# Conditioned token mixing, grouped convolution and expert-gated feed-forward over 32 tiles

A Trainium2 kernel in raw Bass, and a series of changes to it. Each change is traced through the code, then its result is given.

The kernel works on 32 tiles of 128 rows in 34 pipelined steps: four unrolled, thirteen pairs in a hardware loop, and four unrolled again. SP loads each `x` tile into one of two `xt` slots; TensorE mixes it, VectorE adds the row bias into `y32`, and ScalarE and Pool split that into `y_hi` and `y_lo` for three-term matmuls. Pool also copies `xt` in reordered form into `xtp`, which VectorE adds to the up-projection and LoRA result to form `x1s`. `x1s` is moved by DMA into `xq`, convolved, turned, multiplied by the base weights and completed by a gated delta before VectorE adds `x1b` and SP stores the tile. Every order between engines, DMAs and reused buffers or PSUM banks is carried by explicit semaphore counts.

## The inputs

The reference program's inputs, by name, type and shape:

~~~text
x: float32 [128, 32, 512]
cond_128: float32 [128, 128]
fside_S_0: float32 [32]
L0_cond_W0: float32 [128, 128]
L0_cond_b0: float32 [128]
L0_cond_W1: float32 [128, 128]
L0_cond_b1: float32 [128]
L0_cond_W2: float32 [128, 8]
L0_cond_b2: float32 [8]
L0_cond_weight: float32 [8, 32, 32, 1]
L0_cond_bias_k: float32 [8, 32]
L0_ffn_W_up: float32 [512, 512]
L0_ffn_gate_w: float32 [4, 512]
L0_ffn_expert_bias: float32 [4]
L0_ffn_lora_A: float32 [4, 8, 512]
L0_ffn_lora_B: float32 [4, 512, 8]
L1_cond_weight: float32 [32, 8, 9]
L1_cond_c_weight: float32 [32, 128]
L1_ffn_W_base: float32 [512, 512]
L1_ffn_b_base: float32 [512]
L1_ffn_W_gate: float32 [8, 512]
L1_ffn_A: float32 [8, 16, 512]
L1_ffn_B: float32 [8, 512, 16]
~~~

## The kernel

This version passes the check below. Parts that the changes do not touch are left out, as marked.

~~~python
from contextlib import ExitStack
import concourse.bass as bass
from concourse import mybir
ALU = mybir.AluOpType
ACT = mybir.ActivationFunctionType
AX_X = mybir.AxisListType.X
F32 = mybir.dt.float32
F32R = mybir.dt.float32r
U32 = mybir.dt.uint32
P = 128
B = 128
C = 32
H = 512
SPT = P // C
NT = B // SPT
NQ = 4
NM = H // NQ
KC = H // P
E0, R0 = 4, 8
Z0 = E0 * R0
E1, R1 = 8, 16
KATT = 8
TAPS = 9
GROUPS = 4
GC = C // GROUPS
NP = 8
NB = H // NP
PADB = NB + 1
GP = 2
CG = C // GP
WIN = 2 * NP
PADT = TAPS + 2 * (NP - 1)
HALF = H // 2
L0W = H + Z0 + E0
L1W = HALF + P + E1
XQ = 16 * SPT
EARLY = 4 * P
SOON = 5
REST = 3
LOWEST = -3.4028234663852886e38
def adaln_ffn(nc, x, cond, fside, W0, b0, W1, b1, W2, b2, wmix, bias_k, w_up, gate_w,
# ... lines 42 to 44 left out
    rows_dram = nc.dram_tensor("agg_rows", [B * C], F32, kind="Internal").ap()
    mix_dram = nc.dram_tensor("agg_mix", [B, C * C], F32, kind="Internal").ap()
    with ExitStack() as ctx:
        def sb(name, shape, dt=F32):
            return ctx.enter_context(nc.sbuf_tensor(name, shape, dt))
        def sem(name):
            return ctx.enter_context(nc.semaphore(name))
        def bank(name, banks=1):
            return ctx.enter_context(nc.psum_tensor(name, [P, banks, 512], F32))
# ... lines 54 to 146 left out
        in_wk, mixb_done, mixb_ready, mixb_out, mix_in = (sem("in_wk"), sem("mixb_done"), sem("mixb_ready"),
                                                          sem("mixb_out"), sem("mix_in"))
        mix_zero, xtp_done = sem("mix_zero"), sem("xtp_done")
        lb_done, x1_done, x1b_done = sem("lb_done"), sem("x1_done"), sem("x1b_done")
        xqhi_done, xqlo_done, ct_done = sem("xqhi_done"), sem("xqlo_done"), sem("ct_done")
        conv_done, c32_done, chi_done, clo_done = sem("conv_done"), sem("c32_done"), sem("chi_done"), sem("clo_done")
        c32b_done = sem("c32b_done")
        base_done, gate1_step, m81_ready, e2_ready, hw_done = (sem("base_done"), sem("gate1_step"), sem("m81_ready"),
                                                               sem("e2_ready"), sem("hw_done"))
        zhi_done, slots_ready = sem("zhi_done"), sem("slots_ready")
        ht_done, hthi_done, htlo_done = sem("ht_done"), sem("hthi_done"), sem("htlo_done")
        delta_done, out_done = sem("delta_done"), sem("out_done")
        fills = []
        def up_columns(w, q):
            return w[:, :, 0:H].rearrange("p k (j q m) -> p q k j m", j=2, q=NQ)[:, q]
        for q in range(NQ):
            fills.append(((in_up[q * 2 // NQ], 32), [wup_raw[:, q, k * P:(k + 1) * P] for k in range(KC)], KC, NM,
                          up_columns(up_hi, q), up_columns(up_lo, q)))
        ga = [ga_raw[:, k * P:(k + 1) * P] for k in range(KC)]
        fills.append(((in_small0, 64), ga, KC, Z0 + E0, up_hi[:, :, H:L0W], up_lo[:, :, H:L0W]))
        LB_FILL = len(fills)
# ... lines 168 to 180 left out
        NF = len(fills)
# ... lines 182 to 190 left out
        def fill_bank(n, parts=P):
            _, _, cnt, width, hi, _ = fills[n]
            v = bank_of[n][0:parts, 0:cnt * width].rearrange("p (k d) -> p k d", k=cnt)
            if n == LB_FILL or n < NQ:
                v = v.rearrange("p k (j m) -> p k j m", j=2)
            elif len(hi.shape) == 4:
                v = v.rearrange("p (j k) d -> p j k d", j=2)
            return v
        def lora_columns(w):
            return w.rearrange("p (j q m) -> p q j m", j=2, q=NQ)
        def once(tile):
            return not isinstance(tile, int) or 0 <= tile < NT
        def soon(tile):
            return isinstance(tile, int) and tile < SOON
        def after(eng, sem, count):
            if not isinstance(count, int) or count > 0:
                eng.wait_ge(sem, count)
        FIRST, LAST = 4, NT - 2
        STEPS = NT + 2
        def iterate(eng, body):
            for i in range(FIRST):
                body(i, i % 2)
            with eng.Fori(FIRST // 2, LAST // 2) as pair:
                body(pair * 2, 0)
                body(pair * 2 + 1, 1)
            for i in range(LAST, STEPS):
                body(i, i % 2)
        def pair_count(i, par, off):
            return (i + (off - (par + off) % 2)) * 8 + 16
        def chunk_major(c, gp):
            return c[:].rearrange("m k (b g o) -> m g b k o", b=SPT, g=GP)[:, gp]
        def turned(gp):
            return ps_ct[:, 0, gp * HALF:(gp + 1) * HALF].rearrange("m (b k o) -> m b k o", b=SPT, k=KC)
        def conv_columns(w):
            return w[:].rearrange("k g b (p o) -> k (b p) g o", p=NP)
        def conv_turns():
            return ps_mix[:, 0].rearrange("k (s g o) -> k s g o", s=WIN, g=GP)
        def columns_of(x):
            return x.rearrange("p (m j r) -> p j r m", j=2, r=NQ)
        def shifted(j):
            return x1s[:, NQ:NP, 0:NB] if j == 0 else x1s[:, 0:NQ, 1:PADB]
        ps_of = (ps_conv, ps_mix)
        def mix_columns(half):
            return mix_b[:, :, half * C // 2:(half + 1) * C // 2].rearrange("b i o -> b o i")
        def move_x(eng, gp, b):
            eng.dma_start(xq[:, gp, b], x1s[b * C + gp * CG:b * C + (gp + 1) * CG]).then_inc(xq_in[gp], 16)
        block = ctx.enter_context(nc.Block())
        @block.sync
        def _(sp):
            def load_x(t, par):
                sp.dma_start(xt[:, par], x_rows[bass.ds(t * P, P), :]).then_inc(x_in[par], 16)
            def load_base(half):
                k2 = slice(half * KC // 2, (half + 1) * KC // 2)
                sp.dma_start(wbase_raw[:, k2], w_base.rearrange("(k p) h -> p k h", p=P)[:, k2])\
                    .then_inc(in_base[half], 16)
# ... lines 246 to 269 left out
            sp.dma_start(g1_raw[:], w_gate).then_inc(in_gate, 16)
            sp.dma_start(ebias_s[:], ebias.partition_broadcast(P)).then_inc(in_rows, 16)
            for g in range(GP):
                sp.dma_start(fside_s[:, g:g + 1], fside.rearrange("(g o a) -> g o a", g=GP, a=1)[g].unsqueeze(0)
                             .to_broadcast([NP, CG, 1])).then_inc(in_fside, 16)
            sp.dma_start(a1_raw[:], a1.rearrange("e r d -> (e r) d")).then_inc(in_a1, 16)
            sp.dma_start(bbase_s[:], b_base.partition_broadcast(P)).then_inc(in_rows, 16)
            def body(i, par):
                if once(i):
                    if not isinstance(i, int) or i + 2 < NT:
                        if isinstance(i, int) and i == 0:
                            sp.wait_ge(xtp_done, 1)
                        sp.wait_ge(ylo_done, i + 1)
                        load_x(i + 2, par)
                    sp.wait_ge(x1_done, 2 * (i + 1))
                    for gp in range(GP):
                        for b in range(SPT // 2 + gp):
                            move_x(sp, gp, b)
                if isinstance(i, int) and i < REST:
                    part = (B * C - EARLY) // REST
                    cols = slice(EARLY + i * part, B * C if i == REST - 1 else EARLY + (i + 1) * part)
                    sp.dma_start(rows[:, cols], rows_dram[cols].partition_broadcast(P)).then_inc(rows_in[1], 16)
                if isinstance(i, int) and i == 1:
                    sp.wait_ge(mixb_ready, 2)
                    sp.dma_start(mix_dram, mix_b[:].rearrange("b i o -> b (i o)")).then_inc(mixb_out, 16)
                if isinstance(i, int) and i in (2, 3):
                    if i == 2:
                        sp.wait_ge(mixb_out, 16)
                        sp.wait_ge(mix_zero, 1)
                    for s in range((i - 2) * SPT // 2, (i - 1) * SPT // 2):
                        rows_s = slice(s * C, (s + 1) * C)
                        sp.dma_start(mix_all[rows_s, :, rows_s],
                                     mix_dram.rearrange("(t s) (i o) -> s i t o", s=SPT, o=C)[s]).then_inc(mix_in, 16)
                if once(i - 2):
                    sp.wait_ge(out_done, (i - 1) * 2)
                    sp.dma_start(out_rows[bass.ds((i - 2) * P, P), :], ot[:, par]).then_inc(stored[par], 16)
            iterate(sp, body)
            for par in range(2):
                sp.wait_ge(stored[par], 16 * (NT // 2))
        @block.gpsimd
        def _(pool):
            pool.memset(ident[:], 0.0).then_inc(ident_zero, 1)
            pool.wait_ge(ident_zero, 1)
            pool.affine_select(out=ident[:], in_=ident[:], compare_op=ALU.not_equal, fill=1.0, base=0,
                               pattern=[[-1, P]], channel_multiplier=1).then_inc(ident_ready, 1)
            pool.dma_start(ga_raw[0:Z0], lora_a.rearrange("e r h -> (e r) h")).then_inc(in_small0, 16)
            pool.dma_start(ga_raw[Z0:Z0 + E0], gate_w).then_inc(in_small0, 16)
            for j in range(2):
# ... lines 318 to 320 left out
            pool.iota(iota8[:], [[1, E1]], base=0, channel_multiplier=0,
                      allow_small_or_imprecise_dtypes=True).then_inc(consts_ready, 1)
            pool.iota(iota_e[:], [[1, E0], [0, R0]], base=0, channel_multiplier=0,
                      allow_small_or_imprecise_dtypes=True).then_inc(consts_ready, 1)
            pool.memset(x1s[:], 0.0).then_inc(consts_ready, 1)
            pool.memset(mix_all[:], 0.0).then_inc(mix_zero, 1)
            def make_prod(t):
                after(pool, gsum_done, t * 2)
                pool.tensor_tensor(prod[:], wmix_t[:], att_b[:, bass.ds(t, 1), :].to_broadcast([P, C, KATT]),
                                   ALU.mult).then_inc(prod_done, 1)
            def order_x(t, par):
                pool.tensor_copy(xtp[:, par].rearrange("p (j r m) -> p j r m", j=2, r=NQ), columns_of(xt[:, par]))\
                    .then_inc(xtp_done, 1)
            pool.wait_ge(in_small0, 64)
            for n in range(3):
# ... lines 336 to 343 left out
            def order_rows(to, w, done):
                for half in range(2):
                    cols = slice(half * HALF, (half + 1) * HALF)
                    cp = pool.tensor_copy(to[:, cols].rearrange("d (a k m) -> d a k m", a=2, k=NQ),
                                          w[:, cols].rearrange("d (m k a) -> d a k m", a=2, k=NQ))
                cp.then_inc(done, 1)
            pool.wait_ge(in_base[0], 16)
            for dc in range(KC // 2):
                order_rows(base_p[:, dc], wbase_raw[:, dc], basep_ready)
            pool.wait_ge(y32_done, 1)
            pool.wait_ge(yhi_done, 1)
            pool.tensor_tensor(y_lo[:], y32[:], y_hi[:], ALU.subtract).then_inc(ylo_done, 1)
            pool.wait_ge(in_base[1], 16)
            for dc in range(KC // 2, KC):
                order_rows(base_p[:, dc], wbase_raw[:, dc], basep_ready)
            make_prod(2)
            pool.wait_ge(x_in[0], 16)
            order_x(0, 0)
            pool.wait_ge(in_a1, 16)
            order_rows(a1_p, a1_raw, a1p_ready)
            pool.wait_ge(in_gate, 16)
            order_rows(g1_p, g1_raw, g1p_ready)
            pool.wait_ge(in_b1, 16)
            pool.tensor_copy(b1m_t[:], b1m_raw[:].rearrange("m e q r -> m q e r")).then_inc(b1_copied, 1)
            def body(i, par):
                if once(i - 1):
                    for gp in range(GP):
                        pool.wait_ge(xqhi_done, 2 * i - 1 + gp)
                        pool.wait_ge(xq_in[gp], i * XQ)
                        pool.tensor_tensor(xq_lo[:, gp], xq[:, gp], xq_hi[:, gp], ALU.subtract)\
                            .then_inc(xqlo_done, 1)
                    if isinstance(i, int) and i == 1:
                        pool.wait_ge(in_rows, 32)
                    if once(i + 1):
                        pool.wait_ge(x_in[1 - par], (i + par) * 8 + 16)
                    pool.wait_ge(x1_done, 2 * i)
                    after(pool, out_done, (i - 2) * 2)
                    for j in range(2):
                        pool.tensor_tensor(columns_of(x1b[:, 1 - par])[:, j], shifted(j), columns_of(bbase_s[:])[:, j],
                                           ALU.add).then_inc(x1b_done, 1)
                if isinstance(i, int) and i + 3 < SOON:
                    make_prod(i + 3)
                if once(i + 1):
                    if not once(i - 1):
                        pool.wait_ge(x_in[1 - par], 16)
                    order_x(i + 1, 1 - par)
                if once(i + 1):
                    pool.wait_ge(y32_done, i + 2)
                    pool.wait_ge(yhi_done, i + 2)
                    pool.tensor_tensor(y_lo[:], y32[:], y_hi[:], ALU.subtract).then_inc(ylo_done, 1)
            iterate(pool, body)
        @block.scalar
        def _(act):
# ... lines 397 to 410 left out
            def high_part(n):
                act.wait_ge(fill_done, n + 1)
                if n == LB_FILL:
                    v = fill_bank(n, 3 * Z0)
                    act.activation(lora_columns(lb_w[0:2 * Z0]), v[0:2 * Z0], ACT.Copy).then_inc(fill_hi, 1)
                    act.activation(lora_columns(lb_tmp[2 * Z0:]), v[2 * Z0:], ACT.Copy).then_inc(fill_hi, 1)
                else:
                    act.activation(fills[n][4], fill_bank(n), ACT.Copy).then_inc(fill_hi, 1)
            def x_high(i, gp):
                act.wait_ge(xq_in[gp], i * XQ)
                after(act, conv_done, 2 * i - 3 + gp)
                act.activation(xq_hi[:, gp], xq[:, gp], ACT.Copy).then_inc(xqhi_done, 1)
            def z_high(t):
                act.wait_ge(zt_done, t + 1)
                act.activation(zT[:], ps_turn[0:3 * Z0, 0, 0:P], ACT.Copy).then_inc(zhi_done, 1)
            def conv_out(t):
                act.wait_ge(conv_done, 2 * t + 1)
                after(act, ct_done, 2 * t - 1)
                for b in range(SPT):
                    cols = slice(b * NB, (b + 1) * NB)
                    act.activation(c32[:, 0, cols], ps_of[0][:, 0, cols], ACT.Identity,
                                   bias=biasT[:, 0, bass.ds(t * SPT + b, 1)]).then_inc(c32_done, 1)
            def y_high(t):
                act.wait_ge(y32_done, t + 1)
                act.activation(y_hi[:], y32[:], ACT.Copy).then_inc(yhi_done, 1)
# ... lines 436 to 450 left out
            def body(i, par):
                if once(i - 1):
                    x_high(i, 0)
                if once(i - 2):
                    act.wait_ge(m81_ready, i - 1)
                    act.activation(e2[:], m81[:, 0:1], ACT.Exp, bias=m81[:, 1:2], scale=-1.0).then_inc(e2_ready, 1)
                if once(i - 1):
                    x_high(i, 1)
                if once(i - 2):
                    act.wait_ge(ht_done, i - 1)
                    act.activation(hT_hi[:], ps_turn[:, 0, 0:P], ACT.Copy).then_inc(hthi_done, 1)
                if isinstance(i, int) and i == 0:
                    high_part(NF1)
                    high_part(NF1 + 1)
                if once(i - 1):
                    conv_out(i - 1)
                if once(i):
                    z_high(i)
                if isinstance(i, int) and i == 0:
                    for n in range(NF1 + 2, NF2):
                        high_part(n)
                    y_high(1)
                if once(i - 1):
                    act.wait_ge(ct_done, i * 2)
                    for gp in range(GP):
                        act.activation(chunk_major(c_hi, gp), turned(gp), ACT.Copy).then_inc(chi_done, 1)
                if once(i):
                    act.wait_ge(x1_done, 2 * (i + 1))
                    for gp in range(GP):
                        for b in range(SPT // 2 + gp, SPT):
                            move_x(act, gp, b)
                if once(i + 1) and once(i - 1):
                    y_high(i + 1)
                if isinstance(i, int) and i == 0:
                    for n in range(NF2, NF):
                        high_part(n)
                    act.wait_ge(mixb_done, 1)
                    act.activation(mix_columns(0), ps_conv[:, 0].rearrange("b (o i) -> b o i", i=C), ACT.Copy)\
                        .then_inc(mixb_ready, 1)
            iterate(act, body)
        @block.vector
        def _(dve):
            dve.wait_ge(ident_ready, 1)
            dve.tensor_reduce(quad[:], ident[:].rearrange("p (j r) -> p j r", j=SPT), AX_X, ALU.add)\
                .then_inc(masks_ready, 1)
            dve.tensor_reduce(lane4[:], ident[:].rearrange("p (t j) -> p j t", j=SPT), AX_X, ALU.add)\
                .then_inc(masks_ready, 1)
            dve.tensor_reduce(tile_of[:], ident[:].rearrange("p (t j) -> p t j", j=SPT), AX_X, ALU.add)\
                .then_inc(masks_ready, 1)
            dve.tensor_reduce(group_of[:], ident[0:C, 0:C].rearrange("p (g r) -> p g r", g=GROUPS), AX_X, ALU.add)\
                .then_inc(masks_ready, 1)
            dve.wait_ge(masks_ready, 4)
            dve.tensor_tensor(parity_of[:], group_of[:, 0:GP], group_of[:, GP:GROUPS], ALU.add).then_inc(masks_ready, 1)
            dve.memset(gl0[:], LOWEST).then_inc(masks_ready, 1)
            dve.memset(taps[:], 0.0).then_inc(taps_zero, 1)
            def low_part(n):
                dve.wait_ge(fill_hi, n + 1 + (n >= LB_FILL))
                if n == LB_FILL:
                    dve.tensor_tensor(lora_columns(lb_w[2 * Z0:]), fill_bank(n, 3 * Z0)[2 * Z0:],
                                      lora_columns(lb_tmp[2 * Z0:]), ALU.subtract).then_inc(fill_lo, 1)
                else:
                    dve.tensor_tensor(fills[n][5], fill_bank(n), fills[n][4], ALU.subtract).then_inc(fill_lo, 1)
            def mix_sums(t, half):
                if half == 0:
                    dve.wait_ge(prod_done, t + 1)
                    after(dve, mixw_done, t * 2)
                o2 = slice(half * C // 2, (half + 1) * C // 2)
                dve.tensor_reduce(gsum[:, o2], prod[:, o2], AX_X, ALU.add).then_inc(gsum_done, 1)
            def mix_blocks(t, half):
                if half == 0:
                    dve.wait_ge(gsum_done, t * 2 + 2)
                    after(dve, mix_done, t)
                b2 = slice(half * SPT // 2, (half + 1) * SPT // 2)
                dve.tensor_tensor(mix_w[:, b2], gsum[:].unsqueeze(1).to_broadcast([P, SPT // 2, C]),
                                  quad[:, b2].unsqueeze(2).to_broadcast([P, SPT // 2, C]), ALU.mult)\
                    .then_inc(mixw_done, 1)
            def y_sum(t):
                if isinstance(t, int) and t == EARLY // P:
                    dve.wait_ge(rows_in[1], 16 * REST)
                dve.wait_ge(mix_done, t + 1)
                after(dve, ylo_done, t)
                dve.tensor_tensor(y32[:], ps_mix[:, 0].rearrange("p (k r) -> p k r", k=KC),
                                  rows[:, bass.ds(t * P, P)].unsqueeze(1).to_broadcast([P, KC, P]),
                                  ALU.add).then_inc(y32_done, 1)
# ... lines 535 to 546 left out
            dve.wait_ge(att_step, 2)
            dve.tensor_scalar(negm[:], mx[:], -1.0, None, ALU.mult).then_inc(att_step, 1)
            dve.wait_ge(exp_done, 1)
            dve.reciprocal(exrec[:], exsum[:]).then_inc(att_step, 1)
            dve.wait_ge(att_step, 4)
            dve.tensor_scalar(att[:], ex[:], exrec[:, 0:1], None, ALU.mult).then_inc(att_step, 1)
            dve.wait_ge(att_step, 5)
            dve.wait_ge(masks_ready, 6)
# ... lines 555 to 578 left out
            dve.tensor_copy(wctxT[:], ps_conv[:, 0, 0:C].rearrange("p (g o) -> p g o", g=GP).unsqueeze(2)
                            .to_broadcast([P, GP, NP, CG])).then_inc(wctx_copied, 1)
            low_part(2)
            dve.wait_ge(rows_in[0], 16)
# ... lines 583 to 587 left out
            dve.tensor_tensor(biasT[:], ps_conv[:, 0, 0:GP * B].rearrange("p (g b) -> p g b", g=GP),
                              fside_s[:].unsqueeze(2).to_broadcast([P, GP, B]), ALU.add).then_inc(ctx_ready, 1)
            dve.wait_ge(convhi_ready, 1)
            dve.tensor_tensor(conv_columns(conv_lo), conv_turns(), conv_columns(conv_hi), ALU.subtract)\
# ... lines 592 to 595 left out
            def turned_low(t):
                dve.wait_ge(hthi_done, t + 1)
                dve.tensor_tensor(hT_lo[:], ps_turn[:, 0, 0:P], hT_hi[:], ALU.subtract).then_inc(htlo_done, 1)
            def x1_sum(t, par):
                if isinstance(t, int) and t == 0:
                    dve.wait_ge(consts_ready, 3)
                after(dve, xq_in[0], t * XQ)
                after(dve, xq_in[1], t * XQ)
                after(dve, x1b_done, 2 * t)
                dve.wait_ge(xtp_done, t + 1)
                for j in range(2):
                    dve.wait_ge(lb_done, 2 * t + j + 1)
                    dve.tensor_tensor(shifted(j), ps_up[:, j, 0:HALF].rearrange("p (r m) -> p r m", r=NQ),
                                      xtp[:, par, j * HALF:(j + 1) * HALF].rearrange("p (r m) -> p r m", r=NQ),
                                      ALU.add).then_inc(x1_done, 1)
            def z_low(t):
                dve.wait_ge(zhi_done, t + 1)
                dve.tensor_tensor(zT[Z0:2 * Z0], ps_turn[Z0:2 * Z0, 0, 0:P], zT[Z0:2 * Z0], ALU.subtract)\
                    .then_inc(zT_ready, 1)
            def conv_sum(t):
                dve.wait_ge(conv_done, 2 * t + 2)
                after(dve, ct_done, 2 * t)
                dve.tensor_tensor(c32[:, 1].rearrange("p (b m) -> p b m", b=SPT),
                                  ps_of[1][:, 0, 0:HALF].rearrange("p (b m) -> p b m", b=SPT),
                                  biasT[:, 1, bass.ds(t * SPT, SPT)].unsqueeze(2).to_broadcast([P, SPT, NB]),
                                  ALU.add).then_inc(c32b_done, 1)
            def turn_c(t, gp):
                if gp == 0:
                    after(dve, clo_done, 2 * t)
                if gp == 0:
                    dve.wait_ge(c32_done, (t + 1) * SPT)
                else:
                    dve.wait_ge(c32b_done, t + 1)
                dve.transpose(ps_ct[:, 0, gp * HALF:(gp + 1) * HALF], c32[:, gp]).then_inc(ct_done, 1)
            def out_sum(i, par, j):
                if j == 0:
                    dve.wait_ge(delta_done, i - 1)
                    dve.wait_ge(x1b_done, 2 * (i - 1))
                    after(dve, stored[par], pair_count(i, par, -4))
                dve.tensor_tensor(ot[:, par, j * HALF:(j + 1) * HALF], ps_base[:, j, 0:HALF],
                                  x1b[:, par, j * HALF:(j + 1) * HALF], ALU.add).then_inc(out_done, 1)
            G1 = 5
            G0 = 3
            slots = ps_base[:, 0, L1W:L1W + E1]
            def body(i, par):
                if once(i - 2):
# ... lines 642 to 655 left out
                    dve.wait_ge(e2_ready, t + 1)
                    dve.tensor_scalar(den[:], e2[:], 1.0, None, ALU.add).then_inc(gate1_step, 1)
                    dve.wait_ge(gate1_step, t * G1 + 1)
                    dve.scalar_tensor_tensor(r1[:], slots, ix1[:, 1:2], e2[:].to_broadcast([P, E1]),
# ... lines 660 to 674 left out
                if once(i):
# ... lines 676 to 687 left out
                    else:
                        dve.memset(beat[:], 0.0)
                    dve.max_index(ix0[:], m80[:], gl0[:]).then_inc(gate0_step, 1)
                    dve.wait_ge(gate0_step, i * G0 + 3)
                    after(dve, zt_done, i)
                    dve.scalar_tensor_tensor(zm[:], iota_e[:].rearrange("p e r -> p (e r)").unsqueeze(1)
                                             .to_broadcast([P, 3, Z0]), ix0[:, 0:1],
                                             ps_up[:, 1, HALF:HALF + Z0].unsqueeze(1).to_broadcast([P, 3, Z0]),
                                             ALU.is_equal, ALU.mult).then_inc(z_ready, 1)
                if once(i - 2):
                    turned_low(i - 2)
                if isinstance(i, int) and i == 0:
                    low_part(NF1)
                if once(i - 1):
                    conv_sum(i - 1)
                    turn_c(i - 1, 0)
                if once(i):
                    z_low(i)
                if once(i - 1):
                    turn_c(i - 1, 1)
                if isinstance(i, int) and i == 0:
                    low_part(NF1 + 1)
                if once(i):
                    x1_sum(i, par)
                if once(i - 2):
                    out_sum(i, par, 0)
                if once(i - 1):
                    dve.wait_ge(chi_done, i * 2)
                    for gp in range(GP):
                        dve.tensor_tensor(chunk_major(c_lo, gp), turned(gp), chunk_major(c_hi, gp), ALU.subtract)\
                            .then_inc(clo_done, 1)
                if once(i - 2):
# ... lines 720 to 722 left out
                if isinstance(i, int) and i == 0:
# ... lines 724 to 729 left out
                    dve.wait_ge(fill_lo, NF)
                    dve.tensor_copy(slots, iota8[:]).then_inc(slots_ready, 1)
            iterate(dve, body)
        @block.tensor
        def _(pe):
            pe.wait_ge(ident_ready, 1)
            def fill(n):
                load, blocks, cnt, width, _, _ = fills[n]
                pe.wait_ge(*load)
                if bank_free[n]:
                    pe.wait_ge(*bank_free[n])
                for k, src in enumerate(blocks):
                    rows_in_, cols = src.shape[0], width
                    outp = 3 * Z0 if n == LB_FILL else P
                    mm = pe.transpose(bank_of[n][0:outp, k * cols:(k + 1) * cols], src,
                                      ident[0:rows_in_, 0:rows_in_])
                mm.then_inc(fill_done, 1)
            pe.wait_ge(in_cond, 16)
            pe.transpose(ps_mix[:, 0, 0:P], cond_s[:], ident[:]).then_inc(cond_turned, 1)
            pe.wait_ge(in_mlp[0], 32)
            pe.wait_ge(cond_copied, 1)
            pe.matmul(ps_mix[:, 0, 0:P], W0_s[:], condT[:], start=True, stop=True).then_inc(mlp_done, 1)
            pe.wait_ge(in_mlp[1], 32)
            pe.wait_ge(gelu_done, 1)
            pe.matmul(ps_mix[:, 0, 0:P], W1_s[:], h1T[:], start=True, stop=True).then_inc(mlp_done, 1)
            pe.wait_ge(in_mlp[2], 32)
            pe.wait_ge(gelu_done, 2)
            pe.matmul(ps_mix[:, 0, 0:KATT], h2T[:], W2_s[:], start=True, stop=True).then_inc(mlp_done, 1)
            pe.wait_ge(wmix_copied, 1)
            for k in range(KATT):
                mm = pe.transpose(ps_ct[:, 0, k * C:(k + 1) * C],
                                  wmix_rep[:, k].rearrange("o b i -> o (b i)"), ident[0:C, 0:C])
            mm.then_inc(wmix_turned, 1)
            pe.wait_ge(att_step, 5)
            pe.transpose(ps_mix[0:KATT, 0, 0:P], att[:], ident[:]).then_inc(att_turned, 1)
            pe.wait_ge(in_bias, 16)
            pe.wait_ge(attT_copied, 1)
            pe.matmul(ps_mix[:, 0, 0:C], attT[:], biask_s[:], start=True, stop=True).then_inc(aggb_done, 1)
            pe.wait_ge(spread_ready, 1)
            pe.wait_ge(lane_copied, 1)
            pe.matmul(ps_conv[:, 0, 0:NT * KATT], lane_rep[:].rearrange("p j o -> p (j o)"),
                      att_spread[:].rearrange("p t k -> p (t k)"), start=True, stop=True)\
                .then_inc(attb_done, 1)
            def up_half(t, j, cols, done, turn=None):
                into = ps_up[:, j, 0:cols.stop - cols.start]
                for k in range(KC):
                    if k == 1 and turn is not None:
                        turn(t)
                    for w in (up_hi, up_lo):
                        pe.matmul(into, y_hi[:, k], w[:, k, cols], start=(k == 0 and w is up_hi),
                                  stop=False, skip_group_check=True)
                if j == 1:
                    pe.wait_ge(ylo_done, t + 1)
                for k in range(KC):
                    mm = pe.matmul(into, y_lo[:, k], up_hi[:, k, cols], start=False,
                                   stop=(k == KC - 1), skip_group_check=True)
                mm.then_inc(done, 1)
            def conv(t, gp, turn=None):
                pe.wait_ge(xqhi_done, 2 * t + gp + 1)
                if gp == 0:
                    after(pe, c32_done, t * SPT)
                else:
                    after(pe, c32b_done, t)
                for n, (rhs, w) in enumerate(((xq_hi, conv_hi), (xq_hi, conv_lo), (xq_lo, conv_hi))):
                    if n == 2:
                        if turn is not None:
                            turn(t - 1)
                        pe.wait_ge(xqlo_done, 2 * t + gp + 1)
                    for part in range(2):
                        mm = pe.matmul(ps_of[gp][:, 0, 0:HALF], w[:, gp, part], rhs[:, gp, :, part:part + NB],
                                       start=(n == 0 and part == 0), stop=(n == 2 and part == 1),
                                       skip_group_check=True)
                mm.then_inc(conv_done, 1)
            def turn_hw(t):
                pe.wait_ge(hw_done, t + 1)
                pe.wait_ge(zT_ready, t + 2 if once(t + 1) else NT)
                pe.transpose(ps_turn[:, 0, 0:P], hw[:].rearrange("p e r -> p (e r)"), ident[:])\
                    .then_inc(ht_done, 1)
            def turn_z(t):
                pe.wait_ge(z_ready, t + 1)
                after(pe, htlo_done, t - 1)
                after(pe, zT_ready, t)
                pe.transpose(ps_turn[0:3 * Z0, 0, 0:P],
                             zm[:].rearrange("p a z -> p (a z)"),
                             ident[:]).then_inc(zt_done, 1)
            def lora_delta(t):
                pe.wait_ge(zT_ready, t + 1)
                for j in range(2):
                    pe.matmul(ps_up[:, j, 0:HALF], zT[:], lb_w[:, j * HALF:(j + 1) * HALF],
                              start=False, stop=True, skip_group_check=True).then_inc(lb_done, 1)
            def mix(t, par):
                pe.wait_ge(x_in[par], pair_of_x(t, par))
                if isinstance(t, int) and t < SOON:
                    pe.wait_ge(mixw_done, (t + 1) * 2)
# ... lines 824 to 830 left out
                for k in range(KC):
                    mm = pe.matmul(ps_mix[:, 0, k * P:(k + 1) * P], xt[:, par, k * P:(k + 1) * P], weights,
                                   start=True, stop=True)
                mm.then_inc(mix_done, 1)
            def pair_of_x(t, par):
                return (t - par) * 8 + 16
# ... lines 837 to 845 left out
            for gp in range(GP):
                mm = pe.matmul(ps_conv[:, 0, gp * B:(gp + 1) * B], wctxT[:, gp].rearrange("c p o -> c (p o)"), condT[:],
                               start=True, stop=True)
            mm.then_inc(ctx_done, 1)
            for n in range(3, NF1):
                fill(n)
            pe.wait_ge(taps_ready, 1 + GP)
            pe.wait_ge(y32_done, 1)
            for part in range(2):
                for p in range(NP):
                    s = part * NP + p
                    mm = pe.transpose(ps_mix[:, 0, s * C:(s + 1) * C],
                                      taps_q[:, part * NP + NP - 1 - p].rearrange("o g i q -> o (g i q)"),
                                      ident[0:C, 0:C])
            mm.then_inc(conv_turned, 1)
            pe.wait_ge(fill_lo, LB_FILL)
            def body(i, par):
                last = isinstance(i, int) and i >= NT
                if once(i):
                    pe.wait_ge(yhi_done, i + 1)
                    after(pe, x1_done, i)
                    up_half(i, 1, slice(HALF, L0W), upgate_done)
                if isinstance(i, int) and i < 2:
                    up_half(i, 0, slice(0, HALF), up_done)
                if isinstance(i, int) and i == 0:
                    for n in range(NF1, NF2 - 1):
                        fill(n)
                    pe.wait_ge(fill_lo, NF1)
                if isinstance(i, int) and i == 1:
                    pe.wait_ge(consts_ready, 3)
                    pe.wait_ge(fill_lo, NF)
                    pe.wait_ge(mixb_ready, 2)
                    pe.wait_ge(slots_ready, 1)
                if once(i - 1):
                    if last and once(i - 2):
                        turn_hw(i - 2)
                    conv(i - 1, 0, turn_hw if once(i - 2) and not last else None)
                    conv(i - 1, 1)
                elif last:
                    turn_hw(i - 2)
                if once(i):
                    if isinstance(i, int) and i < 2:
                        turn_z(i)
                    else:
                        up_half(i, 0, slice(0, HALF), up_done, turn_z)
                    if isinstance(i, int) and i == 0:
                        fill(NF2 - 1)
                    lora_delta(i)
                if once(i - 2):
                    pe.wait_ge(hthi_done, i - 1)
                    for n, (lhs, w) in enumerate(((hT_hi, b1_hi), (hT_hi, b1_lo), (hT_lo, b1_hi))):
                        if n == 2:
                            pe.wait_ge(htlo_done, i - 1)
                        for j in range(2):
                            mm = pe.matmul(ps_base[:, j, 0:HALF], lhs[:], w[:, j * HALF:(j + 1) * HALF],
                                           start=False, stop=(n == 2), skip_group_check=True)
                    mm.then_inc(delta_done, 1)
                if once(i + 1):
                    mix(i + 1, 1 - par)
                if isinstance(i, int) and i == 0:
                    for n in range(NF2, NF):
                        fill(n)
                    pe.wait_ge(in_wk, 16)
                    pe.wait_ge(fill_lo, NF2)
                    for half, to in enumerate((ps_conv, ps_turn)):
                        pe.matmul(to[:, 0], attT[:], wk_s[:, half * H:(half + 1) * H], start=True, stop=True)\
                            .then_inc(mixb_done, 1)
                if once(i - 1):
                    for j, width, done in ((0, L1W, basegate_done), (1, HALF, base_done)):
# ... lines 915 to 923 left out
                        for q in range(NQ):
                            mm = pe.matmul(ps_base[:, j, 0:width], c_lo[:, q], base_hi[:, q, j, 0:width],
                                           start=False, stop=(q == NQ - 1), skip_group_check=True)
                        mm.then_inc(done, 1)
                if isinstance(i, int) and i == FIRST - 1:
                    pe.wait_ge(mix_in, 16 * SPT)
            iterate(pe, body)
_INS = ['x', 'cond_128', 'fside_S_0', 'L0_cond_W0', 'L0_cond_b0', 'L0_cond_W1', 'L0_cond_b1', 'L0_cond_W2',
# ... lines 932 to 934 left out
def kernel(**inputs):
# ... lines 936 to 941 left out
    for name in _INS:
        a = _np.ascontiguousarray(inputs[name])
        arrays[f"in_{name}"] = a
        args.append(nc.dram_tensor(f"in_{name}", a.shape, _mybir.dt.from_np(a.dtype), kind="ExternalInput").ap())
    out = nc.dram_tensor("out_x", (B, C, H), F32, kind="ExternalOutput")
# ... lines 947 to 949 left out
~~~

## The check

Each version is built for the chip and then run in the instruction-level simulator with its race detector on. The run must end, and the outputs must be finite and agree with the reference within bounds. A version can fail by a data race (a PSUM bank conflict among them), a semaphore race, a deadlock, NaN or inf, wrong values, a read of memory that it has not written, or a refusal by the build. The simulator fills memory that was never written with NaN and refuses most reads of bytes that still belong to an earlier tile.

## Change 1, to the kernel above

This one passes the check and is taken as given; some later changes start from it.

~~~diff
--- before.py
+++ after.py
@@ -276,15 +276,12 @@
             sp.dma_start(bbase_s[:], b_base.partition_broadcast(P)).then_inc(in_rows, 16)
             def body(i, par):
                 if once(i):
-                    if not isinstance(i, int) or i + 2 < NT:
-                        if isinstance(i, int) and i == 0:
-                            sp.wait_ge(xtp_done, 1)
-                        sp.wait_ge(ylo_done, i + 1)
-                        load_x(i + 2, par)
                     sp.wait_ge(x1_done, 2 * (i + 1))
                     for gp in range(GP):
                         for b in range(SPT // 2 + gp):
                             move_x(sp, gp, b)
+                    if not isinstance(i, int) or i + 2 < NT:
+                        load_x(i + 2, par)
                 if isinstance(i, int) and i < REST:
                     part = (B * C - EARLY) // REST
                     cols = slice(EARLY + i * part, B * C if i == REST - 1 else EARLY + (i + 1) * part)
@@ -353,20 +350,22 @@
             pool.wait_ge(y32_done, 1)
             pool.wait_ge(yhi_done, 1)
             pool.tensor_tensor(y_lo[:], y32[:], y_hi[:], ALU.subtract).then_inc(ylo_done, 1)
+            make_prod(2)
             pool.wait_ge(in_base[1], 16)
             for dc in range(KC // 2, KC):
                 order_rows(base_p[:, dc], wbase_raw[:, dc], basep_ready)
-            make_prod(2)
-            pool.wait_ge(x_in[0], 16)
-            order_x(0, 0)
             pool.wait_ge(in_a1, 16)
             order_rows(a1_p, a1_raw, a1p_ready)
             pool.wait_ge(in_gate, 16)
             order_rows(g1_p, g1_raw, g1p_ready)
+            pool.wait_ge(x_in[0], 16)
+            order_x(0, 0)
             pool.wait_ge(in_b1, 16)
             pool.tensor_copy(b1m_t[:], b1m_raw[:].rearrange("m e q r -> m q e r")).then_inc(b1_copied, 1)
             def body(i, par):
                 if once(i - 1):
+                    if once(i + 1):
+                        pool.wait_ge(x_in[1 - par], (i + par) * 8 + 16)
                     for gp in range(GP):
                         pool.wait_ge(xqhi_done, 2 * i - 1 + gp)
                         pool.wait_ge(xq_in[gp], i * XQ)
@@ -374,8 +373,6 @@
                             .then_inc(xqlo_done, 1)
                     if isinstance(i, int) and i == 1:
                         pool.wait_ge(in_rows, 32)
-                    if once(i + 1):
-                        pool.wait_ge(x_in[1 - par], (i + par) * 8 + 16)
                     pool.wait_ge(x1_done, 2 * i)
                     after(pool, out_done, (i - 2) * 2)
                     for j in range(2):
@@ -469,7 +466,6 @@
                 if isinstance(i, int) and i == 0:
                     for n in range(NF1 + 2, NF2):
                         high_part(n)
-                    y_high(1)
                 if once(i - 1):
                     act.wait_ge(ct_done, i * 2)
                     for gp in range(GP):
@@ -479,7 +475,7 @@
                     for gp in range(GP):
                         for b in range(SPT // 2 + gp, SPT):
                             move_x(act, gp, b)
-                if once(i + 1) and once(i - 1):
+                if once(i + 1):
                     y_high(i + 1)
                 if isinstance(i, int) and i == 0:
                     for n in range(NF2, NF):
@@ -698,6 +694,7 @@
                     turned_low(i - 2)
                 if isinstance(i, int) and i == 0:
                     low_part(NF1)
+                    low_part(NF1 + 1)
                 if once(i - 1):
                     conv_sum(i - 1)
                     turn_c(i - 1, 0)
@@ -705,8 +702,6 @@
                     z_low(i)
                 if once(i - 1):
                     turn_c(i - 1, 1)
-                if isinstance(i, int) and i == 0:
-                    low_part(NF1 + 1)
                 if once(i):
                     x1_sum(i, par)
                 if once(i - 2):
@@ -865,10 +860,10 @@
                     pe.wait_ge(yhi_done, i + 1)
                     after(pe, x1_done, i)
                     up_half(i, 1, slice(HALF, L0W), upgate_done)
-                if isinstance(i, int) and i < 2:
+                if once(i) and not once(i - 1):
                     up_half(i, 0, slice(0, HALF), up_done)
                 if isinstance(i, int) and i == 0:
-                    for n in range(NF1, NF2 - 1):
+                    for n in range(NF1, NF2):
                         fill(n)
                     pe.wait_ge(fill_lo, NF1)
                 if isinstance(i, int) and i == 1:
@@ -884,12 +879,10 @@
                 elif last:
                     turn_hw(i - 2)
                 if once(i):
-                    if isinstance(i, int) and i < 2:
+                    if once(i - 1):
+                        up_half(i, 0, slice(0, HALF), up_done, turn_z)
+                    else:
                         turn_z(i)
-                    else:
-                        up_half(i, 0, slice(0, HALF), up_done, turn_z)
-                    if isinstance(i, int) and i == 0:
-                        fill(NF2 - 1)
                     lora_delta(i)
                 if once(i - 2):
                     pe.wait_ge(hthi_done, i - 1)
~~~

## Change 2, to the kernel above

~~~diff
--- before.py
+++ after.py
@@ -153,7 +153,7 @@
         c32b_done = sem("c32b_done")
         base_done, gate1_step, m81_ready, e2_ready, hw_done = (sem("base_done"), sem("gate1_step"), sem("m81_ready"),
                                                                sem("e2_ready"), sem("hw_done"))
-        zhi_done, slots_ready = sem("zhi_done"), sem("slots_ready")
+        zhi_done, slots_ready, xqlo_last = sem("zhi_done"), sem("slots_ready"), sem("xqlo_last")
         ht_done, hthi_done, htlo_done = sem("ht_done"), sem("hthi_done"), sem("htlo_done")
         delta_done, out_done = sem("delta_done"), sem("out_done")
         fills = []
@@ -301,11 +301,15 @@
                         sp.dma_start(mix_all[rows_s, :, rows_s],
                                      mix_dram.rearrange("(t s) (i o) -> s i t o", s=SPT, o=C)[s]).then_inc(mix_in, 16)
                 if once(i - 2):
-                    sp.wait_ge(out_done, (i - 1) * 2)
-                    sp.dma_start(out_rows[bass.ds((i - 2) * P, P), :], ot[:, par]).then_inc(stored[par], 16)
+                    if isinstance(i, int) and i - 2 == NT - 1:
+                        sp.wait_ge(out_done, NT * 2 - 1)
+                        sp.dma_start(out_rows[(NT - 1) * P:NT * P, 0:HALF], ot[:, par, 0:HALF]).then_inc(stored[par], 16)
+                    else:
+                        sp.wait_ge(out_done, (i - 1) * 2)
+                        sp.dma_start(out_rows[bass.ds((i - 2) * P, P), :], ot[:, par]).then_inc(stored[par], 16)
             iterate(sp, body)
             for par in range(2):
-                sp.wait_ge(stored[par], 16 * (NT // 2))
+                sp.wait_ge(stored[par], 16 * (NT // 2) + 16 * par)
         @block.gpsimd
         def _(pool):
             pool.memset(ident[:], 0.0).then_inc(ident_zero, 1)
@@ -367,7 +371,7 @@
             pool.tensor_copy(b1m_t[:], b1m_raw[:].rearrange("m e q r -> m q e r")).then_inc(b1_copied, 1)
             def body(i, par):
                 if once(i - 1):
-                    for gp in range(GP):
+                    for gp in range(1 if isinstance(i, int) and i == NT else GP):
                         pool.wait_ge(xqhi_done, 2 * i - 1 + gp)
                         pool.wait_ge(xq_in[gp], i * XQ)
                         pool.tensor_tensor(xq_lo[:, gp], xq[:, gp], xq_hi[:, gp], ALU.subtract)\
@@ -488,6 +492,9 @@
                     act.activation(mix_columns(0), ps_conv[:, 0].rearrange("b (o i) -> b o i", i=C), ACT.Copy)\
                         .then_inc(mixb_ready, 1)
             iterate(act, body)
+            act.wait_ge(out_done, NT * 2)
+            act.dma_start(out_rows[(NT - 1) * P:NT * P, HALF:H], ot[:, (NT - 1) % 2, HALF:H])\
+                .then_inc(stored[(NT - 1) % 2], 16)
         @block.vector
         def _(dve):
             dve.wait_ge(ident_ready, 1)
@@ -628,6 +635,8 @@
                     dve.wait_ge(c32b_done, t + 1)
                 dve.transpose(ps_ct[:, 0, gp * HALF:(gp + 1) * HALF], c32[:, gp]).then_inc(ct_done, 1)
             def out_sum(i, par, j):
+                if isinstance(i, int) and i - 2 == NT - 1:
+                    dve.wait_ge(delta_done, NT + j)
                 if j == 0:
                     dve.wait_ge(delta_done, i - 1)
                     dve.wait_ge(x1b_done, 2 * (i - 1))
@@ -694,6 +703,10 @@
                                              .to_broadcast([P, 3, Z0]), ix0[:, 0:1],
                                              ps_up[:, 1, HALF:HALF + Z0].unsqueeze(1).to_broadcast([P, 3, Z0]),
                                              ALU.is_equal, ALU.mult).then_inc(z_ready, 1)
+                if isinstance(i, int) and i == NT:
+                    dve.wait_ge(xqhi_done, 2 * NT)
+                    dve.wait_ge(xq_in[1], NT * XQ)
+                    dve.tensor_tensor(xq_lo[:, 1], xq[:, 1], xq_hi[:, 1], ALU.subtract).then_inc(xqlo_last, 1)
                 if once(i - 2):
                     turned_low(i - 2)
                 if isinstance(i, int) and i == 0:
@@ -794,7 +807,10 @@
                     if n == 2:
                         if turn is not None:
                             turn(t - 1)
-                        pe.wait_ge(xqlo_done, 2 * t + gp + 1)
+                        if gp == 1 and isinstance(t, int) and t == NT - 1:
+                            pe.wait_ge(xqlo_last, 1)
+                        else:
+                            pe.wait_ge(xqlo_done, 2 * t + gp + 1)
                     for part in range(2):
                         mm = pe.matmul(ps_of[gp][:, 0, 0:HALF], w[:, gp, part], rhs[:, gp, :, part:part + NB],
                                        start=(n == 0 and part == 0), stop=(n == 2 and part == 1),
@@ -877,9 +893,9 @@
                     pe.wait_ge(mixb_ready, 2)
                     pe.wait_ge(slots_ready, 1)
                 if once(i - 1):
-                    if last and once(i - 2):
+                    conv(i - 1, 0, turn_hw if once(i - 2) and not last else None)
+                    if last:
                         turn_hw(i - 2)
-                    conv(i - 1, 0, turn_hw if once(i - 2) and not last else None)
                     conv(i - 1, 1)
                 elif last:
                     turn_hw(i - 2)
@@ -893,6 +909,15 @@
                     lora_delta(i)
                 if once(i - 2):
                     pe.wait_ge(hthi_done, i - 1)
+                    if isinstance(i, int) and i - 2 == NT - 1:
+                        for j in range(2):
+                            for n, (lhs, w) in enumerate(((hT_hi, b1_hi), (hT_hi, b1_lo), (hT_lo, b1_hi))):
+                                if n == 2 and j == 0:
+                                    pe.wait_ge(htlo_done, i - 1)
+                                mm = pe.matmul(ps_base[:, j, 0:HALF], lhs[:], w[:, j * HALF:(j + 1) * HALF],
+                                               start=False, stop=(n == 2), skip_group_check=True)
+                            mm.then_inc(delta_done, 1)
+                        return
                     for n, (lhs, w) in enumerate(((hT_hi, b1_hi), (hT_hi, b1_lo), (hT_lo, b1_hi))):
                         if n == 2:
                             pe.wait_ge(htlo_done, i - 1)
~~~

The change splits the last tile's work: VectorE computes `xq_lo[:, 1]`, `turn_hw` moves between the two convolutions, and the delta and output store go by halves. Two things are to be checked: whether the waits on `xqlo_last`, `hthi_done` and `ht_done` across VectorE, ScalarE and TensorE form no cycle, and whether the `delta_done`, `out_done` and `stored` counts match the halves they guard.

At `i` = 32 VectorE reaches the new subtraction after `e2_ready` at 31, so ScalarE has passed that `Exp` and next issues `x_high(32, 1)`. Its waits are `xq_in[1]` and `conv_done` at 62, raised by `conv(30, 1)` in the previous step, and it stands ahead of the `ht_done` wait. Hence `xqhi_done` reaches 64 and `xqlo_last` 1 without `ht_done`. `conv(31, 0)` needs `xqhi_done` 63, `c32_done` 124 and Pool's `xqlo_done` 63. Then `turn_hw(30)` raises `ht_done`, ScalarE raises `hthi_done`, and `turned_low(30)` follows the subtraction. No wait points back.

Tiles 0 to 30 leave `delta_done` at 31 and `out_done` at 62. The last tile's halves raise `delta_done` to 32 and 33, each on its final matmul, and `out_sum` waits for `NT + j`. Each half has its own `ps_base` bank. `out_done` at 63 and 64 releases the two half stores. `stored[1]` collects 15 * 16 + 2 * 16 = 272, which equals `16 * (NT // 2) + 16 * par`; `stored[0]` collects 256.

Verdict: it passes the check.

Result: the version passed the check.

## Change 3, on top of change 1

~~~diff
--- before.py
+++ after.py
@@ -276,12 +276,13 @@
             sp.dma_start(bbase_s[:], b_base.partition_broadcast(P)).then_inc(in_rows, 16)
             def body(i, par):
                 if once(i):
+                    if not isinstance(i, int) or i + 2 < NT:
+                        sp.wait_ge(ylo_done, i + 1)
+                        load_x(i + 2, par)
                     sp.wait_ge(x1_done, 2 * (i + 1))
                     for gp in range(GP):
                         for b in range(SPT // 2 + gp):
                             move_x(sp, gp, b)
-                    if not isinstance(i, int) or i + 2 < NT:
-                        load_x(i + 2, par)
                 if isinstance(i, int) and i < REST:
                     part = (B * C - EARLY) // REST
                     cols = slice(EARLY + i * part, B * C if i == REST - 1 else EARLY + (i + 1) * part)
@@ -364,8 +365,6 @@
             pool.tensor_copy(b1m_t[:], b1m_raw[:].rearrange("m e q r -> m q e r")).then_inc(b1_copied, 1)
             def body(i, par):
                 if once(i - 1):
-                    if once(i + 1):
-                        pool.wait_ge(x_in[1 - par], (i + par) * 8 + 16)
                     for gp in range(GP):
                         pool.wait_ge(xqhi_done, 2 * i - 1 + gp)
                         pool.wait_ge(xq_in[gp], i * XQ)
@@ -373,6 +372,8 @@
                             .then_inc(xqlo_done, 1)
                     if isinstance(i, int) and i == 1:
                         pool.wait_ge(in_rows, 32)
+                    if once(i + 1):
+                        pool.wait_ge(x_in[1 - par], (i + par) * 8 + 16)
                     pool.wait_ge(x1_done, 2 * i)
                     after(pool, out_done, (i - 2) * 2)
                     for j in range(2):
~~~

The change moves `load_x` back ahead of the `x1_done` wait, guarded by `ylo_done` alone, and moves Pool's `x_in` wait below the `xq_lo` subtractions. Two things are to be checked: whether `order_x(0, 0)` has read `xt[:, 0]` before `load_x(2, 0)` writes it, and whether `order_x(i + 1, 1 - par)` still runs only after its tile has landed in `xt`.

At `i` = 0 SP waits for `ylo_done` at 1 and then issues `load_x(2, 0)` into `xt[:, 0]`. Pool raises that count in its prologue after `y32_done` at 1, and `y_sum(0)` waits for `mix_done` at 1, so TensorE's read of tile 0 is covered. The other reader, `order_x(0, 0)`, stands further down Pool's prologue, behind `make_prod(2)`, the waits on `in_base[1]`, `in_a1` and `in_gate`, and the `order_rows` copies. Its own wait is `x_in[0]` at 16, which tile 0's load meets and which stays met when the new load adds 16 more.

So nothing keeps that load's write from landing before or during the copy. `xtp[:, 0]` can receive rows of tile 2, and `x1_sum(0, 0)` would add them as tile 0: a data race on `xt`, harmful on a chip too.

The second place holds. The moved wait asks `x_in[0]` for 32 at `i` = 1 and `x_in[1]` for 32 at `i` = 2, and it still stands ahead of `order_x(i + 1, 1 - par)`. The fault lies in tile 0's copy alone.

Verdict: it fails with a data race.

Result: the version failed with a data race.

~~~text
RaceCondition: Single-core race (core 0)
READ(xt) without proper synchronization with prior op WRITE(xt) that updates x_in0 to 32, but this READ only waited on x_in0 >= 16. The prior op is SDMA packets on HWDGE queue of SP (qSPDynamicHW) engines 0,1,2,3,4,5,6,7,8,9,10,11,12,13,14,15 (#25 on engine 0).
Prior Instruction I-80 :  SP DMACopy wait:S[ylo_done]>=1 out=[dt.float32@xt_set:[[1024, 128], [1, 512]]] in=[dt.float32@in_x_set+131072:[[512, 128], [1, 512]]] queue=qSPDynamicHW mode=Copy oob_is_err=True cce_op=AluOpType.bypass single_packet=False ant_dge_precooked=True  update:S[x_in0]+=16
Current Instruction I-267 :  PL TensorCopy wait:S[x_in0]>=16 out=[dt.float32@xtp_set:[[1024, 128], [1, 512]]] in=[dt.float32@xt_set:[[1024, 128], [1, 8], [8, 64]]]  update:S[xtp_done]++1
~~~

## Change 4, on top of change 1

~~~diff
--- before.py
+++ after.py
@@ -276,12 +276,15 @@
             sp.dma_start(bbase_s[:], b_base.partition_broadcast(P)).then_inc(in_rows, 16)
             def body(i, par):
                 if once(i):
+                    if not isinstance(i, int) or i + 2 < NT:
+                        if isinstance(i, int) and i == 0:
+                            sp.wait_ge(xtp_done, 1)
+                        sp.wait_ge(ylo_done, i + 1)
+                        load_x(i + 2, par)
                     sp.wait_ge(x1_done, 2 * (i + 1))
                     for gp in range(GP):
                         for b in range(SPT // 2 + gp):
                             move_x(sp, gp, b)
-                    if not isinstance(i, int) or i + 2 < NT:
-                        load_x(i + 2, par)
                 if isinstance(i, int) and i < REST:
                     part = (B * C - EARLY) // REST
                     cols = slice(EARLY + i * part, B * C if i == REST - 1 else EARLY + (i + 1) * part)
@@ -364,8 +367,6 @@
             pool.tensor_copy(b1m_t[:], b1m_raw[:].rearrange("m e q r -> m q e r")).then_inc(b1_copied, 1)
             def body(i, par):
                 if once(i - 1):
-                    if once(i + 1):
-                        pool.wait_ge(x_in[1 - par], (i + par) * 8 + 16)
                     for gp in range(GP):
                         pool.wait_ge(xqhi_done, 2 * i - 1 + gp)
                         pool.wait_ge(xq_in[gp], i * XQ)
@@ -373,6 +374,8 @@
                             .then_inc(xqlo_done, 1)
                     if isinstance(i, int) and i == 1:
                         pool.wait_ge(in_rows, 32)
+                    if once(i + 1):
+                        pool.wait_ge(x_in[1 - par], (i + par) * 8 + 16)
                     pool.wait_ge(x1_done, 2 * i)
                     after(pool, out_done, (i - 2) * 2)
                     for j in range(2):
~~~

The change moves `load_x` back ahead of the `x1_done` wait with its `xtp_done` and `ylo_done` waits, and moves Pool's `x_in` wait below the `xq_lo` subtractions. Two things are to be checked: whether `order_x(0, 0)`, late in Pool's prologue, can run without anything SP issues after its `xtp_done` wait, and whether `ylo_done` at `i + 1` implies that all reads of `xt[:, par]` are finished.

At `i` = 0 SP stops at `sp.wait_ge(xtp_done, 1)`, with `load_x(2, 0)`, its `move_x` calls and the late row parts behind it. `order_x(0, 0)` now stands behind Pool's `in_a1` and `in_gate` waits, and SP issues those DMAs above `def body`. The body's first load is tile 2, so `x_in[0]` at 16 belongs to tile 0. Pool's `y32_done` at 1 comes from `y_sum(0)`, which waits for the late rows only at tile `EARLY // P` = 4. `xtp_done` rises without SP's body.

Pool raises `ylo_done` to 1 ahead of `order_x(0, 0)`, and the `xtp_done` wait covers that read. For `i` from 1 on, `i + 1` is raised at the end of Pool's body `i - 1`, behind `order_x(i, par)`. The Trainium skill's "GPSIMD Engine Reference" says that an instruction completes when all eight cores are done and that each core finishes its share before starting the next, so the copy has ended. The same subtraction waits for `y32_done` at `i + 1`, and `y_sum(i)` for `mix_done` at `i + 1`, so `mix(i)` has ended too.

Verdict: it passes the check.

Result: the version passed the check.
